# Embedding bags and lookups feeding a three-layer scoring MLP

A Trainium2 kernel in raw Bass, and a series of changes to it. Each change is traced through the code, then its result is given.

The sync engine streams 80 chunks of 128 multi-hot rows into a resident SBUF buffer `x`, first the columns of phase A and then those of phase B. The vector engine converts them from int32 to fp32 in place and counts each conversion on `x_float`, while the tensor engine waits on that count and accumulates director and actor bags in PSUM, two chunks (one pair) at a time. Before, between and after the pairs the tensor engine also issues other work, among it the table lookup, the genre bag, the transposes of the gathered area rows and of `h1`, first-layer products per bag (`z_done`), and the second layer (`h2_done`). The vector engine interleaves its conversions with `add_mean` and `sum_scores`, which divide by bag counts, add into `h1` and reduce to scores; the scalar engine copies PSUM sums to SBUF. All cross-engine order comes from explicit semaphore counts.

## The reference

~~~python
import numpy as np
import jax
import jax.numpy as jnp
def _softmax(x, axis=-1):
    return jax.nn.softmax(x, axis=axis)
def _gelu(x):
    return jax.nn.gelu(x, approximate=True)
def _silu(x):
    return jax.nn.silu(x)
def _sigmoid(x):
    return jax.nn.sigmoid(x)
def _layernorm(x, axis=-1, eps=1e-05):
    m = jnp.mean(x, axis=axis, keepdims=True)
    v = jnp.var(x, axis=axis, keepdims=True)
    return (x - m) / jnp.sqrt(v + eps)
def _scatter_add(tgt, idx, src, axis=0):
    return tgt.at[idx].add(src)
def _segment_sum(src, seg, n):
    return jax.ops.segment_sum(src, seg, n)
kernel_name = 'mk_rec_standalone_d1_rec_r8_082f31'
def setup_inputs(seed: int=0):
    np.random.seed(seed)
    _w = jnp.asarray
    def _rec_inputs():
        import jax
        import jax.numpy as jnp
        _rk = jax.random.key(seed)
        r_x = jax.random.randint(jax.random.fold_in(_rk, 1), (512, 10246), 0, 2, jnp.int32)
        return r_x
    r_x = _rec_inputs()
    def _L0_rec_setup():
        import jax, jax.numpy as jnp
        import numpy as np
        B = 2048
        D = 32
        def _mean_bag(multi_hot_f, W):
            out = multi_hot_f @ W.T
            return out / jnp.sum(multi_hot_f, axis=1, keepdims=True)
        key = jax.random.key(seed)
        ks = jax.random.split(key, 16)
        s = 0.02
        inp = {'x': jax.random.randint(ks[0], (B, 10246), 0, 2, dtype=jnp.int64) if jax.config.jax_enable_x64 else jax.random.randint(ks[0], (B, 10246), 0, 2, dtype=jnp.int32), 'emb_rate': jax.random.normal(ks[1], (6, D), jnp.float32) * s, 'W_genre': jax.random.normal(ks[2], (D, 25), jnp.float32) * s, 'W_director': jax.random.normal(ks[3], (D, 2186), jnp.float32) * s, 'W_actor': jax.random.normal(ks[4], (D, 8030), jnp.float32) * s, 'emb_gender': jax.random.normal(ks[5], (2, D), jnp.float32) * s, 'emb_age': jax.random.normal(ks[6], (7, D), jnp.float32) * s, 'emb_occ': jax.random.normal(ks[7], (21, D), jnp.float32) * s, 'emb_area': jax.random.normal(ks[8], (3402, D), jnp.float32) * s, 'W1': jax.random.normal(ks[9], (64, 8 * D), jnp.float32) * s, 'b1': jnp.zeros((64,), jnp.float32), 'W2': jax.random.normal(ks[10], (64, 64), jnp.float32) * s, 'b2': jnp.zeros((64,), jnp.float32), 'Wout': jax.random.normal(ks[11], (1, 64), jnp.float32) * s, 'bout': jnp.zeros((1,), jnp.float32)}
        return inp
    _L0_rec_all = _L0_rec_setup()
    _L0_rec_in = {k: v for k, v in _L0_rec_all.items() if k in ('emb_rate', 'W_genre', 'W_director', 'W_actor', 'emb_gender', 'emb_age', 'emb_occ', 'emb_area', 'W1', 'b1', 'W2', 'b2', 'Wout', 'bout')}
    del _L0_rec_all
    return {'r_x': r_x, 'L0_rec_emb_rate': _L0_rec_in['emb_rate'], 'L0_rec_W_genre': _L0_rec_in['W_genre'], 'L0_rec_W_director': _L0_rec_in['W_director'], 'L0_rec_W_actor': _L0_rec_in['W_actor'], 'L0_rec_emb_gender': _L0_rec_in['emb_gender'], 'L0_rec_emb_age': _L0_rec_in['emb_age'], 'L0_rec_emb_occ': _L0_rec_in['emb_occ'], 'L0_rec_emb_area': _L0_rec_in['emb_area'], 'L0_rec_W1': _L0_rec_in['W1'], 'L0_rec_b1': _L0_rec_in['b1'], 'L0_rec_W2': _L0_rec_in['W2'], 'L0_rec_b2': _L0_rec_in['b2'], 'L0_rec_Wout': _L0_rec_in['Wout'], 'L0_rec_bout': _L0_rec_in['bout']}
def reference(r_x, L0_rec_emb_rate, L0_rec_W_genre, L0_rec_W_director, L0_rec_W_actor, L0_rec_emb_gender, L0_rec_emb_age, L0_rec_emb_occ, L0_rec_emb_area, L0_rec_W1, L0_rec_b1, L0_rec_W2, L0_rec_b2, L0_rec_Wout, L0_rec_bout):
    import jax
    import jax.numpy as jnp
    def _L0_rec_ref(x, emb_rate, W_genre, W_director, W_actor, emb_gender, emb_age, emb_occ, emb_area, W1, b1, W2, b2, Wout, bout):
        import jax, jax.numpy as jnp
        import numpy as np
        B = 2048
        D = 32
        def _mean_bag(multi_hot_f, W):
            out = multi_hot_f @ W.T
            return out / jnp.sum(multi_hot_f, axis=1, keepdims=True)
        rate_idx = x[:, 0]
        genre = x[:, 1:26].astype(jnp.float32)
        director = x[:, 26:2212].astype(jnp.float32)
        actor = x[:, 2212:10242].astype(jnp.float32)
        gender_idx = x[:, 10242]
        age_idx = x[:, 10243]
        occ_idx = x[:, 10244]
        area_idx = x[:, 10245]
        item_emb = jnp.concatenate([emb_rate[rate_idx], _mean_bag(genre, W_genre), _mean_bag(director, W_director), _mean_bag(actor, W_actor)], axis=1)
        user_emb = jnp.concatenate([emb_gender[gender_idx], emb_age[age_idx], emb_occ[occ_idx], emb_area[area_idx]], axis=1)
        h = jnp.concatenate([item_emb, user_emb], axis=1)
        h = jax.nn.relu(h @ W1.T + b1)
        h = jax.nn.relu(h @ W2.T + b2)
        return h @ Wout.T + bout
    y = _L0_rec_ref(r_x, L0_rec_emb_rate, L0_rec_W_genre, L0_rec_W_director, L0_rec_W_actor, L0_rec_emb_gender, L0_rec_emb_age, L0_rec_emb_occ, L0_rec_emb_area, L0_rec_W1, L0_rec_b1, L0_rec_W2, L0_rec_b2, L0_rec_Wout, L0_rec_bout)
    return y
_drawn_inputs = setup_inputs
def setup_inputs(seed=0):
    import zlib
    import numpy as np
    out = dict(_drawn_inputs(seed))
    spreads = {'L0_rec_b1': (0.0, 0.1), 'L0_rec_b2': (0.0, 0.1)}
    factors = {'L0_rec_emb_rate': 5.955,
     'L0_rec_W_genre': 8.0,
     'L0_rec_W_director': 176.995,
     'L0_rec_W_actor': 200.0,
     'L0_rec_emb_gender': 3.702,
     'L0_rec_emb_age': 4.55,
     'L0_rec_emb_occ': 7.127,
     'L0_rec_emb_area': 6.097}
    for name, (base, spread) in spreads.items():
        noise = np.random.default_rng([zlib.crc32(name.encode()), seed]).standard_normal(out[name].shape)
        drawn = base * np.exp(spread * noise) if base else spread * noise
        out[name] = jnp.asarray(drawn.astype(out[name].dtype))
    for name, factor in factors.items():
        out[name] = (out[name] * factor).astype(out[name].dtype)
    return out
~~~

## The kernel

This version passes the check below.

~~~python
import concourse.bass as bass
from concourse import mybir
from contextlib import ExitStack
P = 128
BATCH = 512
BLOCKS = BATCH // P
D = 32
HID = 64
BAG = D + 1
Z = HID + 1
GENRE, DIRECTOR, ACTOR = 25, 2186, 8030
AREA_ROWS = 3402
TABLES = (6, 2, 7, 21)
TROWS = sum(TABLES)
DIR_CHUNKS = DIRECTOR // P
DIR_REST = DIRECTOR - DIR_CHUNKS * P
ACT_CHUNKS = -(-ACTOR // P)
CHUNKS = 1 + DIR_CHUNKS + ACT_CHUNKS
STREAMED = CHUNKS - 1
GENRE_AT, TABLE_AT = 32, 64
PAIR = 2
assert STREAMED % PAIR == 0
A, B = 0, 1
PHASE_BLOCKS = (range(0, BLOCKS - 1), range(BLOCKS - 1, BLOCKS))
WIDTH = [len(b) * P for b in PHASE_BLOCKS]
FIRST = [b[0] * P for b in PHASE_BLOCKS]
X_AT = [BATCH, BATCH + STREAMED * WIDTH[A]]
X_COLS = BATCH + STREAMED * BATCH
SLOTS = 4
A_GROUP = 4
A_LOOPS = STREAMED // (A_GROUP * SLOTS)
A_BEFORE = 3
assert A_LOOPS * A_GROUP * SLOTS == STREAMED
B_LOADS = [16, 16, 16, 8, 8, 4, 4, 4, 2, 2]
assert sum(B_LOADS) == STREAMED
B_STEP = 4
B_STEPS = [min(B_STEP, n) for n in B_LOADS for _ in range(0, n, B_STEP)]
COLS = {}
_at = 0
for _name, _n in (("idx", 4), ("tables", P), ("w1_tables", HID), ("w1_area", HID), ("r_genre", Z),
                  ("r_director", Z), ("r_actor", Z), ("w2", Z), ("wout", Z)):
    COLS[_name] = (_at, _at + _n)
    _at += _n
PCOLS = _at
def chunk_at(phase, c):
    return X_AT[phase] + (c - 1) * WIDTH[phase]
def build(nc, x_rows, area_index, weights, params, emb_area, out):
    fp32 = mybir.dt.float32
    int32 = mybir.dt.int32
    ALU = mybir.AluOpType
    ACT = mybir.ActivationFunctionType
    with ExitStack() as ctx:
        def sb(name, shape, dt=fp32):
            return ctx.enter_context(nc.sbuf_tensor(name, shape, dt))
        def sem(name):
            return ctx.enter_context(nc.semaphore(name))
        x = sb("x", [P, X_COLS], fp32)
        x_int = x[:, :].bitcast(int32)
        w = sb("w", [P, CHUNKS * BAG])
        par = sb("par", [P, PCOLS])
        ident = sb("ident", [P, P])
        area_raw = sb("area_raw", [P, BLOCKS], int32)
        area_clamped = sb("area_clamped", [P, BLOCKS])
        area_wrap = sb("area_wrap", [P, BLOCKS])
        area_row = sb("area_row", [P, BLOCKS], int32)
        area_emb = sb("area_emb", [P, BLOCKS * D])
        area_t = sb("area_t", [BAG, BATCH])
        clamped = sb("clamped", [P, BATCH])
        is_row = sb("is_row", [P, BATCH])
        onehot = sb("onehot", [P, BATCH])
        table_t = sb("table_t", [P, BATCH])
        genre_sum = sb("genre_sum", [BAG, BATCH])
        director_sum = sb("director_sum", [P, BATCH])
        actor_sum = sb("actor_sum", [P, BATCH])
        recip = sb("recip", [P, 3, BLOCKS])
        h1 = sb("h1", [P, BLOCKS, HID])
        h1_t = sb("h1_t", [Z, BATCH])
        scored = sb("scored", [P, BLOCKS, Z])
        y = sb("y", [P, BLOCKS])
        bank = [ctx.enter_context(nc.psum_tensor(name, [P, BATCH], fp32)) for name in (
            "ps_actor_a", "ps_actor_b", "ps_director_a", "ps_director_b", "ps_genre", "ps_table", "ps_area", "ps_user")]
        ps_actor = bank[0:2]
        ps_director = bank[2:4]
        ps_genre, ps_table, ps_area, ps_user = bank[4:8]
        def blocks_of(t):
            return t[:, :].rearrange("p (c n) -> p c n", c=BLOCKS)
        ps_z = [blocks_of(ps_table), blocks_of(ps_user)]
        ps_h1 = [ps_genre, ps_area]
        ps_h2 = [blocks_of(ps_director[A]), blocks_of(ps_actor[A])]
        ps_user = blocks_of(ps_user)
        def col(name, rows=slice(0, P)):
            a, b = COLS[name]
            return par[rows, a:b]
        area_index_in = sem("area_index_in")
        params_in = sem("params_in")
        weights_in = [sem(f"weights_in{i}") for i in range(3)]
        mixed_in = sem("mixed_in")
        a_in = [sem(f"a_in{s}") for s in range(SLOTS)]
        b_in = [sem(f"b_in{i}") for i in range(len(B_LOADS))]
        x_float = sem("x_float")
        zeroed = sem("zeroed")
        ident_zero = sem("ident_zero")
        ident_ready = sem("ident_ready")
        area_step = sem("area_step")
        area_gathered = sem("area_gathered")
        hot_step = sem("hot_step")
        onehot_ready = sem("onehot_ready")
        table_picked = sem("table_picked")
        table_copied = sem("table_copied")
        area_turned = sem("area_turned")
        area_copied = sem("area_copied")
        user_done = sem("user_done")
        user_copied = sem("user_copied")
        genre_done = sem("genre_done")
        genre_copied = sem("genre_copied")
        director_done = sem("director_done")
        director_copied = sem("director_copied")
        actor_done = sem("actor_done")
        actor_copied = sem("actor_copied")
        z_done = [sem(f"z_done{bag}") for bag in range(3)]
        recip_done = [sem(f"recip_done{bag}") for bag in range(3)]
        mean_added = [sem(f"mean_added{bag}") for bag in range(3)]
        h1_turned = sem("h1_turned")
        h1_copied = sem("h1_copied")
        h2_done = sem("h2_done")
        scores_summed = sem("scores_summed")
        out_done = sem("out_done")
        W_PARTS = [0, 1 + DIR_CHUNKS, 1 + DIR_CHUNKS + ACT_CHUNKS // 2, CHUNKS]
        block = ctx.enter_context(nc.Block())
        @block.sync
        def _(sync):
            sync.dma_start(x_int[:, 0:BATCH], x_rows[:, 0:BATCH]).then_inc(mixed_in, 16)
            n = A_GROUP * WIDTH[A]
            for s in range(SLOTS):
                at = chunk_at(A, 1 + A_GROUP * s)
                sync.dma_start(x_int[:, at:at + n], x_rows[:, at:at + n]).then_inc(a_in[s], 16)
            with sync.Fori(1, A_LOOPS) as k:
                for s in range(SLOTS):
                    sync.wait_ge(a_in[s], k * 16)
                    at = k * (SLOTS * n) + chunk_at(A, 1 + A_GROUP * s)
                    sync.dma_start(x_int[:, bass.ds(at, n)], x_rows[:, bass.ds(at, n)]).then_inc(a_in[s], 16)
            c = 1
            for i, chunks in enumerate(B_LOADS):
                if i < SLOTS:
                    sync.wait_ge(a_in[i], A_LOOPS * 16)
                at, n = chunk_at(B, c), chunks * WIDTH[B]
                sync.dma_start(x_int[:, at:at + n], x_rows[:, at:at + n]).then_inc(b_in[i], 16)
                c += chunks
            sync.wait_ge(scores_summed, BLOCKS)
            sync.dma_start(out, y[:, :]).then_inc(out_done, 16)
            sync.wait_ge(out_done, 16)
        @block.scalar
        def _(act):
            act.dma_start(area_raw[:, :], area_index).then_inc(area_index_in, 16)
            act.dma_start(par[:, :], params).then_inc(params_in, 16)
            for i in range(3):
                a, b = W_PARTS[i] * BAG, W_PARTS[i + 1] * BAG
                act.dma_start(w[:, a:b], weights[:, a:b]).then_inc(weights_in[i], 16)
            act.wait_ge(table_picked, 1)
            nc.scalar.copy(table_t[:, :], ps_table[:, :]).then_inc(table_copied, 1)
            act.wait_ge(genre_done, 1)
            nc.scalar.copy(genre_sum[:, :], ps_genre[0:BAG, :]).then_inc(genre_copied, 1)
            act.wait_ge(area_turned, 1)
            nc.scalar.copy(area_t[0:D, :], ps_area[0:D, :]).then_inc(area_copied, 1)
            act.wait_ge(zeroed, 4)
            for phase in (A, B):
                cs = slice(FIRST[phase], FIRST[phase] + WIDTH[phase])
                act.wait_ge(director_done, phase + 1)
                for half in (0, 64):
                    nc.scalar.copy(director_sum[half:half + BAG, cs], ps_director[phase][half:half + BAG, 0:WIDTH[phase]])\
                        .then_inc(director_copied, 1)
                if phase == B:
                    act.wait_ge(h1_turned, 1)
                    nc.scalar.activation(h1_t[0:HID, 0:WIDTH[A]], ps_h1[A][0:HID, 0:WIDTH[A]], ACT.Relu)\
                        .then_inc(h1_copied, 1)
                act.wait_ge(actor_done, phase + 1)
                for half in (0, 64) if phase == A else (64,):
                    nc.scalar.copy(actor_sum[half:half + BAG, cs], ps_actor[phase][half:half + BAG, 0:WIDTH[phase]])\
                        .then_inc(actor_copied, 1)
            act.wait_ge(h1_turned, 2)
            nc.scalar.activation(h1_t[0:HID, FIRST[B]:BATCH], ps_h1[B][0:HID, 0:WIDTH[B]], ACT.Relu)\
                .then_inc(h1_copied, 1)
        @block.gpsimd
        def _(pool):
            pool.memset(ident[:, :], 0.0).then_inc(ident_zero, 1)
            pool.wait_ge(ident_zero, 1)
            pool.affine_select(out=ident[:, :], in_=ident[:, :], compare_op=ALU.not_equal, fill=1.0,
                               base=0, pattern=[[-1, P]], channel_multiplier=1).then_inc(ident_ready, 1)
            pool.memset(director_sum[:, :], 0.0).then_inc(zeroed, 1)
            pool.wait_ge(zeroed, 1)
            pool.memset(actor_sum[:, :], 0.0).then_inc(zeroed, 1)
            pool.wait_ge(zeroed, 2)
            pool.memset(area_t[D:D + 1, :], 1.0).then_inc(zeroed, 1)
            pool.wait_ge(zeroed, 3)
            pool.memset(h1_t[HID:HID + 1, :], 1.0).then_inc(zeroed, 1)
            pool.wait_ge(area_step, 3)
            for c in range(BLOCKS):
                pool.indirect_dma_start(area_emb[:, c * D:(c + 1) * D], None, emb_area,
                                        bass.IndirectOffsetOnAxis(ap=area_row[:, c:c + 1], axis=0))\
                    .then_inc(area_gathered, 16)
        @block.vector
        def _(dve):
            dve.wait_ge(area_index_in, 16)
            nc.vector.tensor_scalar(area_clamped[:, :], area_raw[:, :], float(-AREA_ROWS),
                                    float(AREA_ROWS - 1), ALU.max, ALU.min).then_inc(area_step, 1)
            dve.wait_ge(area_step, 1)
            nc.vector.tensor_scalar(area_wrap[:, :], area_clamped[:, :], 0.0, float(AREA_ROWS),
                                    ALU.is_lt, ALU.mult).then_inc(area_step, 1)
            dve.wait_ge(area_step, 2)
            nc.vector.tensor_tensor(area_row[:, :], area_clamped[:, :], area_wrap[:, :],
                                    ALU.add).then_inc(area_step, 1)
            dve.wait_ge(mixed_in, 16)
            nc.vector.tensor_copy(x[:, 0:BATCH], x_int[:, 0:BATCH]).then_inc(x_float, 1)
            dve.wait_ge(params_in, 16)
            dve.wait_ge(x_float, 1)
            rows = slice(TABLE_AT, TABLE_AT + TROWS)
            nc.vector.tensor_scalar(clamped[rows, :], x[rows, 0:BATCH], par[rows, 0:1], par[rows, 1:2],
                                    ALU.max, ALU.min).then_inc(hot_step, 1)
            dve.wait_ge(hot_step, 1)
            nc.vector.tensor_scalar(is_row[rows, :], clamped[rows, :], par[rows, 2:3], None,
                                    ALU.is_equal).then_inc(hot_step, 1)
            dve.wait_ge(hot_step, 2)
            nc.vector.scalar_tensor_tensor(onehot[rows, :], clamped[rows, :], par[rows, 3:4], is_row[rows, :],
                                           ALU.is_equal, ALU.add).then_inc(onehot_ready, 1)
            def convert_a(first, end):
                with dve.Fori(first, end) as k:
                    for s in range(SLOTS):
                        dve.wait_ge(a_in[s], k * 16 + 16)
                        for j in range(0, A_GROUP, PAIR):
                            at = k * (SLOTS * A_GROUP * WIDTH[A]) + chunk_at(A, 1 + A_GROUP * s + j)
                            n = PAIR * WIDTH[A]
                            nc.vector.tensor_copy(x[:, bass.ds(at, n)], x_int[:, bass.ds(at, n)]).then_inc(x_float, 1)
            def convert_b(loads):
                for i in loads:
                    dve.wait_ge(b_in[i], 16)
                    first = 1 + sum(B_LOADS[:i])
                    for c in range(first, first + B_LOADS[i], B_STEP):
                        at, n = chunk_at(B, c), min(B_STEP, B_LOADS[i]) * WIDTH[B]
                        nc.vector.tensor_copy(x[:, at:at + n], x_int[:, at:at + n]).then_inc(x_float, 1)
            def add_mean(bag, blocks, ps):
                a, b = blocks[0], blocks[-1] + 1
                dve.wait_ge(z_done[bag], b)
                nc.vector.reciprocal(recip[:, bag, a:b], ps[:, a:b, HID]).then_inc(recip_done[bag], 1)
                dve.wait_ge(recip_done[bag], 1 if bag == 0 or a == 0 else 2)
                if bag:
                    dve.wait_ge(mean_added[bag - 1], b)
                else:
                    dve.wait_ge(user_copied, 1)
                for c in blocks:
                    nc.vector.scalar_tensor_tensor(h1[:, c, :], ps[:, c, 0:HID], recip[:, bag, c:c + 1],
                                                   h1[:, c, :], ALU.mult, ALU.add).then_inc(mean_added[bag], 1)
            def sum_scores(phase):
                dve.wait_ge(h2_done, phase + 1)
                for c in PHASE_BLOCKS[phase]:
                    nc.vector.scalar_tensor_tensor(scored[:, c, :], ps_h2[phase][:, c, 0:Z], 0.0, col("wout"),
                                                   ALU.max, ALU.mult, accum_out=y[:, c:c + 1]).then_inc(scores_summed, 1)
            convert_a(0, A_BEFORE)
            dve.wait_ge(user_done, 1)
            nc.vector.tensor_copy(h1[:, :, :], ps_user[:, :, 0:HID]).then_inc(user_copied, 1)
            add_mean(0, range(BLOCKS), ps_z[A])
            add_mean(1, PHASE_BLOCKS[A], ps_z[A])
            convert_a(A_BEFORE, A_LOOPS)
            convert_b(range(0, 1))
            add_mean(2, PHASE_BLOCKS[A], ps_z[A])
            convert_b(range(1, 2))
            add_mean(1, PHASE_BLOCKS[B], ps_z[B])
            convert_b(range(2, 3))
            sum_scores(A)
            convert_b(range(3, len(B_LOADS)))
            dve.wait_ge(actor_done, 2)
            dve.wait_ge(zeroed, 2)
            nc.vector.tensor_copy(actor_sum[0:BAG, FIRST[B]:BATCH], ps_actor[B][0:BAG, 0:WIDTH[B]])\
                .then_inc(actor_copied, 1)
            add_mean(2, PHASE_BLOCKS[B], ps_z[B])
            sum_scores(B)
        @block.tensor
        def _(pe):
            def mixed(rows):
                return w[rows, 0:BAG], x[rows, 0:BATCH]
            def bag_chunk(phase, c):
                half = 64 * (c % 2)
                director = c <= DIR_CHUNKS
                ps = (ps_director if director else ps_actor)[phase]
                first = c == 1 if director else c <= DIR_CHUNKS + PAIR
                last = c > DIR_CHUNKS - PAIR if director else c > CHUNKS - 1 - PAIR
                at = chunk_at(phase, c)
                done = nc.tensor.matmul(ps[half:half + BAG, 0:WIDTH[phase]], w[:, c * BAG:(c + 1) * BAG],
                                        x[:, at:at + WIDTH[phase]], start=first, stop=last)
                if c == DIR_CHUNKS:
                    done.then_inc(director_done, 1)
                if c == CHUNKS - 1:
                    done.then_inc(actor_done, 1)
            pe.wait_ge(weights_in[0], 16)
            pe.wait_ge(x_float, 1)
            wt, xt = mixed(slice(GENRE_AT, GENRE_AT + 32))
            nc.tensor.matmul(ps_genre[0:BAG, :], wt, xt, start=True, stop=True).then_inc(genre_done, 1)
            wt, xt = mixed(slice(0, 32))
            for phase in (A, B):
                nc.tensor.matmul(ps_director[phase][0:BAG, 0:WIDTH[phase]], wt,
                                 xt[:, FIRST[phase]:FIRST[phase] + WIDTH[phase]], start=True, stop=False)
            pe.wait_ge(onehot_ready, 1)
            pe.wait_ge(params_in, 16)
            rows = slice(TABLE_AT, TABLE_AT + TROWS)
            nc.tensor.matmul(ps_table[:, :], col("tables", rows), onehot[rows, :],
                             start=True, stop=True).then_inc(table_picked, 1)
            def turn_area():
                pe.wait_ge(area_gathered, 16 * BLOCKS)
                pe.wait_ge(ident_ready, 1)
                for c in range(BLOCKS):
                    last = nc.tensor.transpose(ps_area[0:D, c * P:(c + 1) * P],
                                               area_emb[:, c * D:(c + 1) * D], ident[:, :])
                last.then_inc(area_turned, 1)
            def user_layer_one():
                pe.wait_ge(area_copied, 1)
                pe.wait_ge(zeroed, 4)
                pe.wait_ge(table_copied, 1)
                for c in range(BLOCKS):
                    cs = slice(c * P, (c + 1) * P)
                    nc.tensor.matmul(ps_user[:, c, 0:HID], area_t[:, cs], col("w1_area", slice(0, BAG)),
                                     start=True, stop=False)
                    last = nc.tensor.matmul(ps_user[:, c, 0:HID], table_t[:, cs], col("w1_tables"),
                                            start=False, stop=True)
                last.then_inc(user_done, 1)
            def bag_layer_one(bag, blocks, ps, sums, rows, r):
                for c in blocks:
                    nc.tensor.matmul(ps[:, c, 0:Z], sums[rows, c * P:(c + 1) * P], col(r, rows),
                                     start=True, stop=True).then_inc(z_done[bag], 1)
            both = slice(0, 64 + BAG)
            def director_layer_one(phase):
                pe.wait_ge(director_copied, 2 * phase + 2)
                if phase == A:
                    pe.wait_ge(mean_added[0], BLOCKS)
                else:
                    pe.wait_ge(user_copied, 1)
                bag_layer_one(1, PHASE_BLOCKS[phase], ps_z[phase], director_sum, both, "r_director")
            def actor_layer_one(phase):
                pe.wait_ge(actor_copied, 2 * phase + 2)
                pe.wait_ge(mean_added[1], PHASE_BLOCKS[phase][-1] + 1)
                bag_layer_one(2, PHASE_BLOCKS[phase], ps_z[phase], actor_sum, both, "r_actor")
            def turn_layer_one(phase):
                for c in PHASE_BLOCKS[phase]:
                    pe.wait_ge(mean_added[2], c + 1)
                    at = c * P - FIRST[phase]
                    last = nc.tensor.transpose(ps_h1[phase][0:HID, at:at + P], h1[:, c, :], ident[:, :])
                last.then_inc(h1_turned, 1)
            def layer_two(phase):
                pe.wait_ge(h1_copied, phase + 1)
                for c in PHASE_BLOCKS[phase]:
                    last = nc.tensor.matmul(ps_h2[phase][:, c, 0:Z], h1_t[:, c * P:(c + 1) * P],
                                            col("w2", slice(0, Z)), start=True, stop=True)
                last.then_inc(h2_done, 1)
            for c in range(1, CHUNKS, PAIR):
                pe.wait_ge(x_float, 1 + (c + 1) // PAIR)
                for chunk in range(c, c + PAIR):
                    if chunk in W_PARTS[1:3]:
                        pe.wait_ge(weights_in[W_PARTS.index(chunk)], 16)
                    bag_chunk(A, chunk)
                if c // PAIR == 13:
                    turn_area()
                if c // PAIR == 17:
                    user_layer_one()
                    pe.wait_ge(genre_copied, 1)
                    bag_layer_one(0, range(BLOCKS), ps_z[A], genre_sum, slice(0, BAG), "r_genre")
                if c // PAIR == 21:
                    director_layer_one(A)
            step, ends = 0, []
            for n in B_STEPS:
                step += n
                ends.append(step)
            for c in range(1, CHUNKS, PAIR):
                behind = [i for i, end in enumerate(ends) if end >= c + PAIR - 1][0]
                pe.wait_ge(x_float, 1 + STREAMED // PAIR + behind + 1)
                for chunk in range(c, c + PAIR):
                    bag_chunk(B, chunk)
                if c // PAIR == 3:
                    actor_layer_one(A)
                if c // PAIR == 9:
                    turn_layer_one(A)
                if c // PAIR == 11:
                    director_layer_one(B)
                if c // PAIR == 15:
                    layer_two(A)
            actor_layer_one(B)
            turn_layer_one(B)
            layer_two(B)
def kernel(r_x, L0_rec_emb_rate, L0_rec_W_genre, L0_rec_W_director, L0_rec_W_actor, L0_rec_emb_gender,
           L0_rec_emb_age, L0_rec_emb_occ, L0_rec_emb_area, L0_rec_W1, L0_rec_b1, L0_rec_W2, L0_rec_b2,
           L0_rec_Wout, L0_rec_bout):
    import numpy as np
    import concourse.bacc as bacc
    from concourse import mybir
    from concourse.bass_utils import run_bass_kernel_spmd
    x = np.asarray(r_x)
    W1, W2 = np.asarray(L0_rec_W1), np.asarray(L0_rec_W2)
    xt = x.reshape(P, BLOCKS, x.shape[1]).transpose(2, 1, 0).reshape(x.shape[1], BATCH)
    d0, a0, u0 = 1 + GENRE, 1 + GENRE + DIRECTOR, 1 + GENRE + DIRECTOR + ACTOR
    rows = np.zeros((CHUNKS * P, BATCH), x.dtype)
    rows[0:DIR_REST] = xt[d0 + DIR_CHUNKS * P:a0]
    rows[GENRE_AT:GENRE_AT + GENRE] = xt[1:d0]
    at = TABLE_AT
    for n, source in zip(TABLES, (0, u0, u0 + 1, u0 + 2)):
        rows[at:at + n] = xt[source]
        at += n
    rows[P:P + DIR_CHUNKS * P] = xt[d0:d0 + DIR_CHUNKS * P]
    rows[P + DIR_CHUNKS * P:P + DIR_CHUNKS * P + ACTOR] = xt[a0:u0]
    rows = rows.reshape(CHUNKS, P, BATCH).transpose(1, 0, 2)
    x_rows = np.concatenate([rows[:, 0]] + [
        rows[:, 1:, FIRST[phase]:FIRST[phase] + WIDTH[phase]].reshape(P, STREAMED * WIDTH[phase])
        for phase in (A, B)], axis=1)
    wt = np.zeros((CHUNKS * P, BAG), W1.dtype)
    wt[:, D] = 1.0
    wd = np.asarray(L0_rec_W_director).T
    wt[0:DIR_REST, 0:D] = wd[DIR_CHUNKS * P:]
    wt[GENRE_AT:GENRE_AT + GENRE, 0:D] = np.asarray(L0_rec_W_genre).T
    wt[P:P + DIR_CHUNKS * P, 0:D] = wd[0:DIR_CHUNKS * P]
    wt[P + DIR_CHUNKS * P:P + DIR_CHUNKS * P + ACTOR, 0:D] = np.asarray(L0_rec_W_actor).T
    weights = np.ascontiguousarray(wt.reshape(CHUNKS, P, BAG).transpose(1, 0, 2)).reshape(P, CHUNKS * BAG)
    params = np.zeros((P, PCOLS), W1.dtype)
    def put(name, row, block):
        a = COLS[name][0]
        params[row:row + block.shape[0], a:a + block.shape[1]] = block
    tables = (L0_rec_emb_rate, L0_rec_emb_gender, L0_rec_emb_age, L0_rec_emb_occ)
    w1_at = (0, 4 * D, 5 * D, 6 * D)
    row = TABLE_AT
    for t, n in enumerate(TABLES):
        for j in range(n):
            params[row + j, 0:4] = (-n, n - 1, j, j - n)
        params[row:row + n, COLS["tables"][0] + t * D:COLS["tables"][0] + (t + 1) * D] = np.asarray(tables[t])
        put("w1_tables", t * D, W1[:, w1_at[t]:w1_at[t] + D].T)
        row += n
    put("w1_area", 0, W1[:, 7 * D:8 * D].T)
    put("w1_area", D, np.asarray(L0_rec_b1).reshape(1, HID))
    for name, block, halves in (("r_genre", 1, (0,)), ("r_director", 2, (0, 64)), ("r_actor", 3, (0, 64))):
        for half in halves:
            put(name, half, W1[:, block * D:(block + 1) * D].T)
            params[half + D, COLS[name][0] + HID] = 1.0
    put("w2", 0, W2.T)
    put("w2", HID, np.asarray(L0_rec_b2).reshape(1, HID))
    params[HID, COLS["w2"][1] - 1] = 1.0
    params[:, COLS["wout"][0]:COLS["wout"][1] - 1] = np.asarray(L0_rec_Wout)
    params[:, COLS["wout"][1] - 1] = np.asarray(L0_rec_bout)
    arrays = {
        "x_rows": x_rows,
        "area_index": np.ascontiguousarray(x[:, u0 + 3].reshape(P, BLOCKS)),
        "weights": weights,
        "params": params,
        "emb_area": np.ascontiguousarray(np.asarray(L0_rec_emb_area)),
    }
    nc = bacc.Bacc("TRN2", target_bir_lowering=False, num_devices=1)
    args = [nc.dram_tensor(name, a.shape, mybir.dt.from_np(a.dtype), kind="ExternalInput").ap()
            for name, a in arrays.items()]
    out = nc.dram_tensor("out", (P, BLOCKS), mybir.dt.float32, kind="ExternalOutput").ap()
    build(nc, *args, out)
    got = run_bass_kernel_spmd(nc, [arrays], core_ids=[0]).results[0]["out"]
    return got.reshape(BATCH, 1)
~~~

## The check

Each version is built for the chip and then run in the instruction-level simulator with its race detector on. The run must end, and the outputs must be finite and agree with the reference within bounds. A version can fail by a data race (a PSUM bank conflict among them), a semaphore race, a deadlock, NaN or inf, wrong values, a read of memory that it has not written, or a refusal by the build. The simulator fills memory that was never written with NaN and refuses most reads of bytes that still belong to an earlier tile.

## Change 1, to the kernel above

~~~diff
--- before.py
+++ after.py
@@ -31,7 +31,7 @@
 A_LOOPS = STREAMED // (A_GROUP * SLOTS)
 A_BEFORE = 3
 assert A_LOOPS * A_GROUP * SLOTS == STREAMED
-B_LOADS = [16, 16, 16, 8, 8, 4, 4, 4, 2, 2]
+B_LOADS = [16, 16, 16, 16, 8, 4, 2, 2]
 assert sum(B_LOADS) == STREAMED
 B_STEP = 4
 B_STEPS = [min(B_STEP, n) for n in B_LOADS for _ in range(0, n, B_STEP)]
@@ -260,13 +260,13 @@
             add_mean(0, range(BLOCKS), ps_z[A])
             add_mean(1, PHASE_BLOCKS[A], ps_z[A])
             convert_a(A_BEFORE, A_LOOPS)
-            convert_b(range(0, 1))
+            convert_b(range(0, 2))
             add_mean(2, PHASE_BLOCKS[A], ps_z[A])
-            convert_b(range(1, 2))
+            convert_b(range(2, 3))
             add_mean(1, PHASE_BLOCKS[B], ps_z[B])
-            convert_b(range(2, 3))
+            convert_b(range(3, 4))
             sum_scores(A)
-            convert_b(range(3, len(B_LOADS)))
+            convert_b(range(4, len(B_LOADS)))
             dve.wait_ge(actor_done, 2)
             dve.wait_ge(zeroed, 2)
             nc.vector.tensor_copy(actor_sum[0:BAG, FIRST[B]:BATCH], ps_actor[B][0:BAG, 0:WIDTH[B]])\
@@ -372,13 +372,12 @@
                 pe.wait_ge(x_float, 1 + STREAMED // PAIR + behind + 1)
                 for chunk in range(c, c + PAIR):
                     bag_chunk(B, chunk)
-                if c // PAIR == 3:
+                if c // PAIR == 10:
                     actor_layer_one(A)
-                if c // PAIR == 9:
+                if c // PAIR == 18:
                     turn_layer_one(A)
-                if c // PAIR == 11:
                     director_layer_one(B)
-                if c // PAIR == 15:
+                if c // PAIR == 26:
                     layer_two(A)
             actor_layer_one(B)
             turn_layer_one(B)
~~~

The change regroups `B_LOADS` into eight loads, redistributes the `convert_b` calls around the `add_mean` and `sum_scores` calls, and moves the tensor engine's phase-B insertion points later. Two things are to be checked: whether the conversions before each `add_mean` and `sum_scores` cover every pair the tensor engine needs to signal `z_done` or `h2_done`, and whether `director_layer_one(B)` writes `ps_user` only after `user_copied`.

`convert_a` leaves `x_float` at 41, and `convert_b(range(0, 2))` adds eight steps of four chunks, giving 49. In phase B the tensor engine waits for 42 + `behind` before each pair. Pair 10 ends at chunk 22, so `behind` is 5 and it needs 47; `actor_layer_one(A)` then posts the three `z_done[2]`. `convert_b(range(2, 3))` gives 53, and pair 18, ending at chunk 38, needs 51. `director_layer_one(B)` also needs `director_copied` at 4, whose copies follow chunk 17 in pair 8 and precede the scalar engine's wait on `h1_turned`. `convert_b(range(3, 4))` gives 57, and pair 26 needs 55 for `h2_done`. The last four loads add five, reaching the 62 that pair 39 needs. Every awaited count is reachable.

`ps_z[B]` is a view of `ps_user`. Its earlier reader is `nc.vector.tensor_copy(h1[:, :, :], ps_user[:, :, 0:HID]).then_inc(user_copied, 1)`, the only increment of that semaphore. `director_layer_one(B)` executes `pe.wait_ge(user_copied, 1)` ahead of `bag_layer_one`, so block 3 is overwritten only after the copy has finished reading.

Verdict: it passes the check.

Result: the version passed the check.

## Change 2, on top of change 1

~~~diff
--- before.py
+++ after.py
@@ -260,13 +260,13 @@
             add_mean(0, range(BLOCKS), ps_z[A])
             add_mean(1, PHASE_BLOCKS[A], ps_z[A])
             convert_a(A_BEFORE, A_LOOPS)
-            convert_b(range(0, 2))
+            convert_b(range(0, 1))
             add_mean(2, PHASE_BLOCKS[A], ps_z[A])
+            convert_b(range(1, 2))
+            add_mean(1, PHASE_BLOCKS[B], ps_z[B])
             convert_b(range(2, 3))
-            add_mean(1, PHASE_BLOCKS[B], ps_z[B])
-            convert_b(range(3, 4))
             sum_scores(A)
-            convert_b(range(4, len(B_LOADS)))
+            convert_b(range(3, len(B_LOADS)))
             dve.wait_ge(actor_done, 2)
             dve.wait_ge(zeroed, 2)
             nc.vector.tensor_copy(actor_sum[0:BAG, FIRST[B]:BATCH], ps_actor[B][0:BAG, 0:WIDTH[B]])\
~~~

The change converts one load instead of two before `add_mean(2, PHASE_BLOCKS[A], ps_z[A])` and shifts the later `convert_b` ranges down by one, leaving the tensor engine's program alone. Two things are to be checked: whether the ranges still convert every load of `B_LOADS` once and in order, and whether the `x_float` counts reached before each `add_mean` let the tensor engine signal its `z_done`.

The four ranges are 0 to 1, 1 to 2, 2 to 3 and 3 to `len(B_LOADS)`, which is 8. They name loads 0 through 7 once each, ascending, so the first place holds.

Before `add_mean(2, PHASE_BLOCKS[A], ps_z[A])` only load 0 is converted: 16 chunks in four steps, taking `x_float` from 41 to 45. Those chunks are pairs 0 to 7. Pair 8 ends at chunk 18, `behind` is 4, and the tensor engine waits for 46. `actor_layer_one(A)`, which posts `z_done[2]`, stands after pair 10.

The vector engine therefore waits for `z_done[2]` at 3 while it is 0; the tensor engine stops at pair 8 for one more `x_float`; that increment belongs to `convert_b(range(1, 2))`, behind the vector engine's wait. The Trainium skill (PSUM — Partial Sum Buffer) states that VectorE's queue is strict FIFO, so the circle is closed. Later, pair 18 would need 51 against 49 and pair 26 would need 55 against 53, but the vector engine meets this wait first.

Verdict: it deadlocks.

Result: the version deadlocked.

~~~text
DeadlockException: Deadlock detected!
simulate(): machine quiescent with 35 timeline(s) still parked — deadlock:
  core 0 I-113: parked on SemWait { wait: SyncWait { sync_type: semaphore, id: 150, ant_name: Some("scores_summed"), wait_mode: sem_ge_imm, wait_value: Some(4), wait_reg: None }, receive_overhead_ns: 0 }
  core 0 I-136: parked on SemWait { wait: SyncWait { sync_type: semaphore, id: 134, ant_name: Some("director_done"), wait_mode: sem_ge_imm, wait_value: Some(2), wait_reg: None }, receive_overhead_ns: 8 }
  core 0 I-137: parked on DeviceAcquire { device: Engine { engine: Activation, component: WAIT_STAGE }, role: OTHER, parts: DeviceParts { mask: 65535, mode: 0 } }
  core 0 I-139: parked on DeviceAcquire { device: Engine { engine: Activation, component: WAIT_STAGE }, role: OTHER, parts: DeviceParts { mask: 65535, mode: 0 } }
[cut]
~~~

## Change 3, to the kernel above

~~~diff
--- before.py
+++ after.py
@@ -361,7 +361,7 @@
                     user_layer_one()
                     pe.wait_ge(genre_copied, 1)
                     bag_layer_one(0, range(BLOCKS), ps_z[A], genre_sum, slice(0, BAG), "r_genre")
-                if c // PAIR == 21:
+                if c // PAIR == 25:
                     director_layer_one(A)
             step, ends = 0, []
             for n in B_STEPS:
~~~

The change moves the phase-A call of `director_layer_one(A)` from after pair 21 to after pair 25 of the tensor engine's phase-A loop. Two things are to be checked: whether its writes to `ps_z[A]` come after every bag-0 read, as counted by `mean_added[0]`, and whether the `x_float` increments from `convert_a(0, A_BEFORE)` carry the tensor engine to the `z_done[1]` that `add_mean` awaits.

`add_mean(0, range(BLOCKS), ps_z[A])` reads `ps_z[A]` first in `nc.vector.reciprocal`, then in four `scalar_tensor_tensor` instructions, each of which waits behind `recip_done[0]` and increments `mean_added[0]`. `director_layer_one(A)` executes `pe.wait_ge(mean_added[0], BLOCKS)`, a count of 4, before its first matmul into that bank. The bag-0 reads are finished by then, so the first place holds.

`convert_a(0, A_BEFORE)` runs three trips of four slots with two conversions each, 24 increments on top of the one for the mixed rows, so `x_float` stands at 25. The tensor engine's pair p waits for p + 2. Pair 17 needs 19, so `user_done` and `z_done[0]` are posted and `add_mean(0, ...)` completes. Pair 23 needs 25 and passes; pair 24 needs 26.

`add_mean(1, PHASE_BLOCKS[A], ps_z[A])` then waits for `z_done[1]` at 3, and it is 0 because its producer stands after pair 25. The tensor engine waits at pair 24 for the 26th increment, which comes from `convert_a(A_BEFORE, A_LOOPS)`, after that `add_mean`. Neither engine can advance.

Verdict: it deadlocks.

Result: the version deadlocked.

~~~text
DeadlockException: Deadlock detected!
simulate(): machine quiescent with 13 timeline(s) still parked — deadlock:
  Core 0: DVE waits for PE, PE waits for DVE.
  The program has branches, so an instruction said to be still to come may never run.
  Core 0: DVE is stuck at I-274 (Reciprocal, kernel.py:243): z_done1 (Sem141) is 0 and must be >= 3. PE I-524 (Matmult, kernel.py:326) would add 1, but comes 6 instructions after I-516, where PE is stuck; 3 more instructions would add to it.
  Core 0: PE is stuck at I-516 (EventSemaphore, just before kernel.py:287): x_float (Sem120) is 25 and must be >= 26. DVE I-290 (TensorCopy, kernel.py:232) would add 1, but comes 9 in
~~~

## Change 4, to the kernel above

~~~diff
--- before.py
+++ after.py
@@ -21,7 +21,7 @@
 PAIR = 2
 assert STREAMED % PAIR == 0
 A, B = 0, 1
-PHASE_BLOCKS = (range(0, BLOCKS - 1), range(BLOCKS - 1, BLOCKS))
+PHASE_BLOCKS = (range(0, BLOCKS // 2), range(BLOCKS // 2, BLOCKS))
 WIDTH = [len(b) * P for b in PHASE_BLOCKS]
 FIRST = [b[0] * P for b in PHASE_BLOCKS]
 X_AT = [BATCH, BATCH + STREAMED * WIDTH[A]]
@@ -31,9 +31,9 @@
 A_LOOPS = STREAMED // (A_GROUP * SLOTS)
 A_BEFORE = 3
 assert A_LOOPS * A_GROUP * SLOTS == STREAMED
-B_LOADS = [16, 16, 16, 8, 8, 4, 4, 4, 2, 2]
+B_LOADS = [8, 8, 8, 8, 8, 8, 8, 8, 4, 4, 2, 2, 2, 2]
 assert sum(B_LOADS) == STREAMED
-B_STEP = 4
+B_STEP = 2
 B_STEPS = [min(B_STEP, n) for n in B_LOADS for _ in range(0, n, B_STEP)]
 COLS = {}
 _at = 0
@@ -260,13 +260,13 @@
             add_mean(0, range(BLOCKS), ps_z[A])
             add_mean(1, PHASE_BLOCKS[A], ps_z[A])
             convert_a(A_BEFORE, A_LOOPS)
-            convert_b(range(0, 1))
+            convert_b(range(0, 2))
             add_mean(2, PHASE_BLOCKS[A], ps_z[A])
-            convert_b(range(1, 2))
+            convert_b(range(2, 4))
             add_mean(1, PHASE_BLOCKS[B], ps_z[B])
-            convert_b(range(2, 3))
+            convert_b(range(4, 5))
             sum_scores(A)
-            convert_b(range(3, len(B_LOADS)))
+            convert_b(range(5, len(B_LOADS)))
             dve.wait_ge(actor_done, 2)
             dve.wait_ge(zeroed, 2)
             nc.vector.tensor_copy(actor_sum[0:BAG, FIRST[B]:BATCH], ps_actor[B][0:BAG, 0:WIDTH[B]])\
~~~

The change splits the batch into two equal phases, cuts `B_LOADS` into fourteen smaller loads with `B_STEP` 2, and redistributes the `convert_b` calls. Two things are to be checked: whether the block-based waits on `z_done`, `recip_done` and `mean_added` match the new `PHASE_BLOCKS`, and whether the conversions before each `add_mean` and `sum_scores` reach the pairs after which the tensor engine produces their inputs.

`PHASE_BLOCKS` is now blocks 0 and 1, then 2 and 3. For phase A, `add_mean` of bags 1 and 2 awaits `z_done` at 2, and `bag_layer_one` posts one per block, so two arrive; `recip_done` is awaited at 1. For phase B, bags 1 and 2 await `z_done` at 4 and `recip_done` at 2, the totals over both phases. `mean_added[0]` receives its four increments from one `add_mean` call; `actor_layer_one` awaits `mean_added[1]` at 2 and then 4, the last block plus one. The counts match.

With `B_STEP` 2 every step is one pair, so pair p of phase B needs 42 + p, starting from `x_float` at 41. `convert_b(range(0, 2))` adds eight, giving 49; pair 3, before `actor_layer_one(A)`, needs 45. `convert_b(range(2, 4))` gives 57; pair 11, before `director_layer_one(B)`, needs 53. `convert_b(range(4, 5))` gives 61; pair 15, before `layer_two(A)`, needs 57. The remaining nine loads add 20, and pair 39 needs exactly 81. Each vector-engine wait is preceded by the conversions its producer requires.

Verdict: it passes the check.

Result: the version passed the check.

## Change 5, to the kernel above

~~~diff
--- before.py
+++ after.py
@@ -31,9 +31,9 @@
 A_LOOPS = STREAMED // (A_GROUP * SLOTS)
 A_BEFORE = 3
 assert A_LOOPS * A_GROUP * SLOTS == STREAMED
-B_LOADS = [16, 16, 16, 8, 8, 4, 4, 4, 2, 2]
+B_LOADS = [8, 8, 8, 8, 8, 8, 8, 8, 4, 4, 2, 2, 2, 2]
 assert sum(B_LOADS) == STREAMED
-B_STEP = 4
+B_STEP = 2
 B_STEPS = [min(B_STEP, n) for n in B_LOADS for _ in range(0, n, B_STEP)]
 COLS = {}
 _at = 0
~~~

The change splits phase B into fourteen smaller loads and lowers `B_STEP` to 2, leaving the `convert_b` ranges and the tensor engine's insertion points as printed. Two things are to be checked: whether the loads converted before each `add_mean` and `sum_scores` cover the pairs preceding the matching `z_done` or `h2_done`, and whether `B_STEPS` counts the same `x_float` increments that `convert_b` issues.

Each of the first eight loads now holds 8 chunks, four pairs, and `convert_b` converts it in four steps of two chunks. Pair p of phase B waits for `x_float` at 42 + p. From 41, `convert_b(range(0, 1))` reaches 45; pair 3 needs 45, so `actor_layer_one(A)` runs and `add_mean(2, PHASE_BLOCKS[A], ps_z[A])` completes. `convert_b(range(1, 2))` reaches 49, covering pairs 4 to 7.

`add_mean(1, PHASE_BLOCKS[B], ps_z[B])` next awaits `z_done[1]` at 4, which is 3 after phase A. The fourth comes from `director_layer_one(B)` after pair 11, but the tensor engine stops at pair 8, needing 50. That increment belongs to `convert_b(range(2, 3))`, behind the vector engine's wait, so each engine waits for the other. `sum_scores(A)` is short too, since pair 15 needs 57 against 53, but it stands later in the vector program.

`B_STEPS` has 32 + 4 + 4 = 40 entries of two chunks, and `convert_b` over all fourteen loads issues the same 40 increments. The second place agrees, and the thresholds above stand.

Verdict: it deadlocks.

Result: the version deadlocked.

~~~text
DeadlockException: Deadlock detected!
simulate(): machine quiescent with 48 timeline(s) still parked — deadlock:
  core 0 I-119: parked on SemWait { wait: SyncWait { sync_type: semaphore, id: 156, ant_name: Some("scores_summed"), wait_mode: sem_ge_imm, wait_value: Some(4), wait_reg: None }, receive_overhead_ns: 0 }
  core 0 I-142: parked on SemWait { wait: SyncWait { sync_type: semaphore, id: 140, ant_name: Some("director_done"), wait_mode: sem_ge_imm, wait_value: Some(2), wait_reg: None }, receive_overhead_ns: 8 }
  core 0 I-143: parked on DeviceAcquire { device: Engine { engine: Activation, component: WAIT_STAGE }, role: OTHER, parts: DeviceParts { mask: 65535, mode: 0 } }
  core 0 I-145: parked on DeviceAcquire { device: Engine { engine: Activation, component: WAIT_STAGE }, role: OTHER, parts: DeviceParts { mask: 65535, mode: 0 } }
[cut]
~~~
